# A change to a kernel

A Trainium2 kernel in raw Bass for eight cores. Each change is traced through the code before it is run; then its result is given, and at the end why.

## The inputs

From the reference program:

~~~python
kernel_name = 'mk_conv_seq_d1_conv_nchw256_8d740e'
_drawn_inputs = setup_inputs
def setup_inputs(seed: int = 0):
    np.random.seed(seed)
    _w = jnp.asarray
    def _rec_inputs():
        import jax
        import jax.numpy as jnp
        _gk = jax.random.key(seed)
        x = -0.0002091 + 1 * jax.random.normal(jax.random.fold_in(_gk, 1), (32, 256, 56, 56), jnp.float32)
        return x
    x = _rec_inputs()
    def _L0_conv_setup():
        import jax, jax.numpy as jnp
        import numpy as np
        B, C, H, W = (32, 256, 56, 56)
        WS = 7
        NH = 4
        DH = 64
        CMID = 256
        EPS = 1e-05
        def _depthwise(x, w):
            return jax.lax.conv_general_dilated(x, w, window_strides=(1, 1), padding='SAME', feature_group_count=x.shape[1], dimension_numbers=('NCHW', 'OIHW', 'NCHW'))
        key = jax.random.key(seed)
        ks = jax.random.split(key, 12)
        return {'x': jax.random.normal(ks[0], (B, C, H, W), jnp.float32), 'bn_gamma': jnp.ones((C,), jnp.float32), 'bn_beta': jnp.zeros((C,), jnp.float32), 'bn_mean': jnp.zeros((C,), jnp.float32), 'bn_var': jnp.ones((C,), jnp.float32), 'w_qk': jax.random.normal(ks[1], (2 * C, C), jnp.float32) * 0.05, 'w_v': jax.random.normal(ks[2], (CMID, C), jnp.float32) * 0.05, 'w_conv3': jax.random.normal(ks[3], (CMID, 1, 3, 3), jnp.float32) * 0.1, 'w_conv5': jax.random.normal(ks[4], (CMID, 1, 5, 5), jnp.float32) * 0.1, 'w_conv7': jax.random.normal(ks[5], (CMID, 1, 7, 7), jnp.float32) * 0.1, 'attn_w': jax.random.uniform(ks[6], (1, CMID, 1, 1), jnp.float32), 'c3_w': jax.random.uniform(ks[7], (1, CMID, 1, 1), jnp.float32), 'c5_w': jax.random.uniform(ks[8], (1, CMID, 1, 1), jnp.float32), 'c7_w': jax.random.uniform(ks[9], (1, CMID, 1, 1), jnp.float32), 'w_proj': jax.random.normal(ks[10], (C, CMID), jnp.float32) * 0.05}
    _L0_conv_all = _L0_conv_setup()
    _L0_conv_in = {k: v for k, v in _L0_conv_all.items() if k in ('bn_gamma', 'bn_beta', 'bn_mean', 'bn_var', 'w_qk', 'w_v', 'w_conv3', 'w_conv5', 'w_conv7', 'attn_w', 'c3_w', 'c5_w', 'c7_w', 'w_proj', )}
    del _L0_conv_all
    return {
        "x": x,
        "L0_conv_bn_gamma": _L0_conv_in["bn_gamma"],
        "L0_conv_bn_beta": _L0_conv_in["bn_beta"],
        "L0_conv_bn_mean": _L0_conv_in["bn_mean"],
        "L0_conv_bn_var": _L0_conv_in["bn_var"],
        "L0_conv_w_qk": _L0_conv_in["w_qk"],
        "L0_conv_w_v": _L0_conv_in["w_v"],
        "L0_conv_w_conv3": _L0_conv_in["w_conv3"],
        "L0_conv_w_conv5": _L0_conv_in["w_conv5"],
        "L0_conv_w_conv7": _L0_conv_in["w_conv7"],
        "L0_conv_attn_w": _L0_conv_in["attn_w"],
        "L0_conv_c3_w": _L0_conv_in["c3_w"],
        "L0_conv_c5_w": _L0_conv_in["c5_w"],
        "L0_conv_c7_w": _L0_conv_in["c7_w"],
        "L0_conv_w_proj": _L0_conv_in["w_proj"],
    }
def setup_inputs(seed=0):
    import zlib
    import numpy as np
    out = dict(_drawn_inputs(seed))
    spreads = {'L0_conv_bn_gamma': (1.0, 0.2),
     'L0_conv_bn_beta': (0.0, 0.1),
     'L0_conv_bn_mean': (0.0, 0.1),
     'L0_conv_bn_var': (1.0, 0.2)}
    factors = {}
    for name, (base, spread) in spreads.items():
        noise = np.random.default_rng([zlib.crc32(name.encode()), seed]).standard_normal(out[name].shape)
        drawn = base * np.exp(spread * noise) if base else spread * noise
        out[name] = jnp.asarray(drawn.astype(out[name].dtype))
    for name, factor in factors.items():
        out[name] = (out[name] * factor).astype(out[name].dtype)
    return out
~~~

## The kernel

This version passes the check below. Parts that the changes do not touch are left out, as marked.

~~~python
from contextlib import ExitStack
import concourse.bass as bass
from concourse import mybir
ALU = mybir.AluOpType
ACT = mybir.ActivationFunctionType
F32 = mybir.dt.float32
F16 = mybir.dt.float16
AX_X = mybir.AxisListType.X
NCORES = 8
P = 128
WS = 7
T = WS * WS
DH = 64
EPS = 1e-5
def window_attention_block(nc, x, w_qk_t, w_v_t, w_proj_t, bn, taps_in, out):
    B, C, HW = x.shape
    H = W = 56
    N1, N2 = H // WS, W // WS
    KC = C // P
    ROW = N2 * T
    PAD = ROW + DH - T
    PAIRS = N2 // 2
    CP = P
    T2 = 2 * T
    BANK = 512
    WB = BANK // P
    NW = N1 * N2
    CB = BANK // NW
    CSTEPS = CP // (2 * CB)
    YW = 4
    SCALE = float(DH) ** -0.5
    G2 = 13
    UP = 64.0
    UP_OUT = 8.0
    PASSES = ((0, 0), (0, 1), (1, 0))
    NP = len(PASSES)
    QUARTERS = ((0, 0), (1, 1), (0, 1), (1, 0))
    TAP_GROUPS = -(-T // WB)
    WARM_UP = 28
    ctx = ExitStack()
    with ctx:
        def sb(name, shape, dt=F32):
            return ctx.enter_context(nc.sbuf_tensor(name, shape, dt))
        def sem(name):
            return ctx.enter_context(nc.semaphore(name))
        ps = ctx.enter_context(nc.psum_tensor("ps", [P, 8, BANK], F32))
        QKB, VB, SB, OB = 0, 2, 4, 6
        QK_ORDER = (2, 3, 0, 1)
        CONVB, CONVB_LAST = (QKB, SB, QKB, SB, OB, QKB, OB, SB), (QKB, SB, VB, QKB, SB, VB, OB, SB)
        CTB = (OB, QKB)
        def conv_banks(i):
            return CONVB if i + 1 < B else CONVB_LAST
        xb = sb("xb", [P, 2, KC, HW])
        xf = sb("xf", [P, 2, KC, ROW])
        xn = sb("xn", [P, 2, 2, KC, N2, DH], F16)
        q = sb("q", [P, 2, KC, PAD], F16)
        k = sb("k", [P, 2, KC, ROW], F16)
        kd_flat = sb("kd", [P, 2 * KC * 2 * ROW], F16)
        vc = sb("vc", [P, NW * CP])
        O = sb("O", [P, 2, N1, ROW])
        taps = sb("taps", [P, 2 * CP * T2 + P - T2], F16)
        Pn = sb("Pn", [P, PAIRS, KC, 2, T])
        ph = sb("ph", [P, 2, 2, PAIRS // 2, KC, 2, DH], F16)
        pt = sb("pt", [P, 2, 2 * PAIRS * KC // 2, P], F16)
        xc_flat = sb("xc", [P, 2 * 2 * 2 * ROW], F16)
        mx = sb("mx", [P, 2, N2])
        sm = sb("sm", [P, 2, N2])
        rs = sb("rs", [P, 2, N2])
        wqk = sb("wqk", [P, 2, KC, 2 * C], F16)
        wv = sb("wv", [P, 2, KC, 2, CP], F16)
        wp = sb("wp", [P, 2, 2, C], F16)
        ident = sb("ident", [P, P])
        zero = sb("zero", [P, 1])
        bnp = sb("bnp", [P, 4, KC])
        bna = sb("bna", [P, 5, KC])
        consts = sb("consts", [P, 2, KC])
        aw = sb("aw", [P, 2])
        ones = sb("ones", [P, 1])
        warm = sb("warm", [P, 1])
        kd = kd_flat[:].rearrange("p (e u o w t) -> p u o e w t", u=2, o=KC, e=2, t=T)
        kd_rows = kd_flat[:].rearrange("p (e u o t) -> p e u o t", u=2, o=KC, e=2)
        xc = xc_flat[:].rearrange("p (u r e t) -> p u r e t", u=2, r=2, e=2)
        NS, NF = WS * G2 * WS, 2 * C
        shift = xc_flat[0:T, 0:NS].rearrange("p (c a b) -> p c a b", a=G2, b=WS)
        weff_flat = xc_flat[0:T, NS:NS + NF].rearrange("p (u c) -> p u c", u=2)
        weff = xc_flat[0:T, NS:NS + NF].rearrange("p (u o e d) -> p u o e d", u=2, o=KC, e=2)
        stage, used = O[:].rearrange("p e r t -> p (e r t)"), [0]
        def staged(n, parts=P):
            used[0] += n
            return stage[0:parts, used[0] - n:used[0]]
        NQ, NV = KC * 2 * C, KC * 2 * CP
        w_in = staged(NQ + NV + 2 * C)
        NK = KC * (T + 25 + 9 + 3) + 2
# ... lines 94 to 105 left out
        pads_zero = sem("pads_zero")
# ... lines 107 to 128 left out
        x_second = sem("x_second_rows_loaded")
        x_loaded = sem("x_loaded")
        stored = sem("stored")
        xf_ready = sem("xf_ready")
        xn_hi = sem("xn_hi")
        xn_lo = sem("xn_lo")
        qk_done = sem("qk_done")
        qk_hi = sem("qk_hi")
        qk_lo = sem("qk_lo")
        k_spread = sem("k_spread")
        v_done = sem("v_done")
        v_hi = sem("v_hi")
        v_lo = sem("v_lo")
        s_done = sem("s_done")
        max_ready = sem("max_ready")
        s_read = sem("s_read")
        exp_ready = sem("exp_ready")
        sum_ready = sem("sum_ready")
        rec_ready = sem("rec_ready")
        p_ready = sem("p_ready")
        p_hi = sem("p_hi")
        p_lo = sem("p_lo")
        p_turned = sem("p_turned")
        pv_done = sem("pv_done")
        o_read = sem("o_read")
        conv_done = sem("conv_done")
# ... lines 155 to 162 left out
        res_done = sem("res_done")
        R1, R2, R4 = N1, 2 * N1, 4 * N1
        C2 = 2 * CSTEPS
        XC_POOL = 5
        XC_VECTOR = N1 - XC_POOL
        def xc_pool(i):
            return XC_POOL if i + 1 < B else 0
        x_v = x.rearrange("b (k p) n -> b p k n", p=P)
        out_v = out.rearrange("b (k p) n -> b p k n", p=P)
        def rows_of(t, lo, hi, a=slice(0, WS)):
            return t.rearrange("p (a i w) -> p a i w", a=WS, i=N1)[:, a, lo:hi]
        EARLY, LATE = 2 * KC, KC
        def pixels(t, r):
            v = t.rearrange("p (a i b j) -> p i j a b", a=WS, i=N1, b=WS, j=N2)
            return v[:, r]
        def tokens(t):
            return t.rearrange("p (j t) -> p j t", t=T)
        Pw = Pn[:, :, :, :, 0:T].rearrange("p (b r) o e k -> p b (r o e) k", b=2)
        S = ps[:, SB:SB + 2, 0:ROW].rearrange("p b (g k) -> p b g k", k=T)
        vq = vc[:].bitcast(F16).rearrange("p (u x c y) -> p u x c y", u=2, x=NW // YW, y=YW)
        conv = vc[0:T2].rearrange("p (h x c y) -> p h x c y", h=2, x=NW // YW, y=YW // 2)
        tap_cols = taps[:, 0:2 * CP * T2].rearrange("p (u c k) -> p u c k", u=2, c=CP)
        taps_f32 = taps[:].bitcast(F32)
        TAP_WORDS = (2 * CP * T2 + P - T2) // 2
        DVE_CLEARS, ACT_CLEARS = TAP_WORDS // 8, 2 * (TAP_WORDS // 8)
        CLEAR = TAP_WORDS // 16
        def qk_parts(u, g):
            src = ps[:, (QKB, QKB + 1, VB, VB + 1)[g], 0:ROW]
            h = QK_ORDER[g]
            return (q[:, u, h, 0:ROW] if h < KC else k[:, u, h - KC]), src
        def wqk_half(half, u):
            n = slice((1 - half) * C, (2 - half) * C)
            return wqk[:, u, :, n], w_in[:, 0:NQ].rearrange("p (k n) -> p k n", k=KC)[:, :, n]
        def window(n):
            return divmod(n, YW)
        def v_parts(u, r, b):
            x0 = (r % N1 * N2 + b * WB) // YW
            bank = (VB if r == N1 else QKB) + b
            return [(vq[:, u, x0 + x],
                     ps[:, bank, x * YW * CP:(x + 1) * YW * CP].rearrange("p (y c) -> p c y", y=YW))
                    for x in range(WB // YW)]
        def v_head(u, n, ob):
            x, y = window(n)
            return vq[:, u, x, ob * DH:(ob + 1) * DH, y]
        def p_split(u, b):
            return ph[:, b, u, :, :, :, 0:T].rearrange("p r o e k -> p (r o e) k")
        def conv_part(i, s, b):
            cps = slice((2 * s + b) * CB, (2 * s + b + 1) * CB)
            return conv[:, :, :, cps], ps[0:T2, conv_banks(i)[s] + b].rearrange("p (n h x y) -> p h x n y", n=CB, h=2, y=YW // 2)
        def tap_part(g, u, e):
            n = min(WB, T - g * WB)
            return (tap_cols[DH * e:DH * e + T, u, :, T * e + g * WB:T * e + g * WB + n],
                    ps[DH * e:DH * e + T, SB + u, 0:n * P].rearrange("p (k c) -> p c k", k=n))
        TAPS_BY_ROW = (0, 0, 2, 4, 6, 8, 10, 12, TAP_GROUPS)
        SCORES_BY_ROW = (0, 8, 12)
        SHIFT_ROWS, SUM_ROWS = (2, 3), (5, 6)
        CONV_BEFORE, CONV_BEFORE_LAST = 2, 3
        LOAD_ROWS, STORE_ROWS = range(2, 2 + EARLY), range(2 + EARLY, 2 + EARLY + KC)
        HALF = N1 // 2
        STORES = 2 * KC
        TAPS_IN_ROW = [range(*TAPS_BY_ROW[r:r + 2]) for r in range(N1)]
        block = ctx.enter_context(nc.Block())
        @block.sync
        def _(sp):
            def load(n, kc, lo, hi, a=slice(0, WS)):
                sp.dma_start(rows_of(xb[:, n % 2, kc], lo, hi, a),
                             rows_of(x_v[n][:, kc], lo, hi, a)).then_inc(x_loaded, 16)
            def store(n, kc, lo, hi):
                sp.dma_start(rows_of(out_v[n][:, kc], lo, hi), rows_of(xb[:, n % 2, kc], lo, hi)).then_inc(stored, 16)
            sp.dma_start(bnp[:], bn).then_inc(bn_loaded, 16)
            for kc in range(KC):
                sp.dma_start(rows_of(xb[:, 0, kc], 0, 1), rows_of(x_v[0][:, kc], 0, 1)).then_inc(x_first, 16)
            sp.dma_start(w_in[:, 0:NQ], w_qk_t).then_inc(wqk_loaded, 16)
            sp.dma_start(k_in, taps_in).then_inc(loads, 16)
            sp.dma_start(w_in[:, NQ:NQ + NV], w_v_t).then_inc(wv_loaded, 16)
            for kc in range(KC):
                sp.dma_start(rows_of(xb[:, 0, kc], 1, 4), rows_of(x_v[0][:, kc], 1, 4)).then_inc(x_second, 16)
            def spread_k(i, r):
                sp.wait_ge(qk_lo, i * R4 + 4 * r + KC)
                for e in range(2):
                    p = slice(DH * e, DH * (e + 1))
                    sp.dma_start(kd_rows[p, e], k[p]).then_inc(k_spread, 16)
            def turn_p(i, r):
                for b in range(2):
                    sp.wait_ge(p_lo, i * R2 + 2 * r + b + 1)
                    if r or i:
                        sp.wait_ge(pv_done, i * R1 + r)
                    sp.dma_start_transpose(pt[:, b], ph[:, b].rearrange("p u r o e k -> p (u r o e k)")).then_inc(
                        p_turned, 16)
            spread_k(0, 0)
            sp.dma_start(w_in[:, NQ + NV:], w_proj_t).then_inc(wp_loaded, 16)
            for kc in range(KC):
                sp.dma_start(rows_of(xb[:, 0, kc], 4, N1), rows_of(x_v[0][:, kc], 4, N1)).then_inc(x_loaded, 16)
            for i in range(B):
                for r in range(1, N1 + 1):
                    if i + 1 < B and r in LOAD_ROWS:
                        sp.wait_ge(s_done, i * R2 + 2 * r)
                        if i and r == LOAD_ROWS[0]:
                            sp.wait_ge(stored, (i * STORES - KC) * 16)
                        kc, part = divmod(r - LOAD_ROWS[0], 2)
                        load(i + 1, kc, 0, HALF, (slice(0, WS // 2), slice(WS // 2, WS))[part])
                    elif i and r in STORE_ROWS:
                        sp.wait_ge(s_done, i * R2 + 2 * r)
                        store(i - 1, r - STORE_ROWS[0], HALF, N1)
                    if r < N1 or i + 1 < B:
                        spread_k(i, r)
                    if i == 0 or r > 1:
                        turn_p(i, r - 1)
                if i + 1 < B:
                    if i:
                        sp.wait_ge(stored, i * STORES * 16)
                    for kc in range(KC):
                        load(i + 1, kc, HALF, N1)
                    sp.wait_ge(res_done, (i + 1) * R2 + 2 * HALF)
                    for kc in range(KC):
                        store(i, kc, 0, HALF)
                    turn_p(i, N1)
            last, cuts = B - 1, (0, 5, N1)
            for lo, hi in zip(cuts, cuts[1:]):
                for kc in range(KC):
                    sp.wait_ge(res_done, B * R2 + 2 * (hi - 1) + kc + 1)
                    sp.dma_start(rows_of(out_v[last][:, kc], lo, hi),
                                 rows_of(xb[:, last % 2, kc], lo, hi)).then_inc(stored, 16)
            sp.wait_ge(stored, (last * STORES + KC * (len(cuts) - 1)) * 16)
        @block.gpsimd
        def _(pool):
            nc.gpsimd.memset(zero[:], 0.0).then_inc(pads_zero, 1)
            nc.gpsimd.memset(ident[:], 0.0).then_inc(pool_chain, 1)
            nc.gpsimd.memset(ones[:], 1.0).then_inc(pool_chain, 1)
            nc.gpsimd.memset(shift_f32, 0.0).then_inc(pool_chain, 1)
            pool.wait_ge(pool_chain, 3)
            nc.gpsimd.affine_select(out=ident[:], in_=ident[:], compare_op=ALU.not_equal, fill=1.0, base=0,
                                    pattern=[[-1, P]], channel_multiplier=1).then_inc(ident_ready, 1)
            nc.gpsimd.memset(xn[:].rearrange("p u b k j t -> p (u b k j) t")[:, :, T:], 0.0).then_inc(pads_zero, 1)
            nc.gpsimd.memset(q[:].rearrange("p u o t -> p (u o) t")[:, :, ROW:], 0.0).then_inc(pads_zero, 1)
            nc.gpsimd.memset(kd_flat[:].bitcast(F32), 0.0).then_inc(pads_zero, 1)
            nc.gpsimd.memset(ph[:].rearrange("p b u r o e k -> p (b u r o e) k")[:, :, T:], 0.0).then_inc(pads_zero, 1)
            R = WS // 2
            for b_out in range(WS):
                lo, hi = max(0, b_out - R), min(WS, b_out + R + 1)
                mid = shift_f32[:, b_out, R:R + WS, lo:hi]
                m = nc.gpsimd.affine_select(out=mid, in_=mid, compare_op=ALU.not_equal, fill=1.0,
                                            base=-(lo - b_out + R), pattern=[[-WS, WS], [-1, hi - lo]],
                                            channel_multiplier=1)
            m.then_inc(shift_drawn, 1)
            def merge_taps():
                steps = [3]
                pool.wait_ge(loads, 16)
                def then(ins):
                    steps[0] += 1
                    ins.then_inc(pool_chain, 1)
                    pool.wait_ge(pool_chain, steps[0])
                def weight(w, n):
                    flat = w.rearrange("p o a b -> p o (a b)")
                    then(nc.gpsimd.tensor_tensor(flat, flat, cw[:, n].unsqueeze(2).broadcast_to(list(flat.shape)),
                                                 ALU.mult))
                weight(w7, 0)
# ... lines 320 to 325 left out
                one = w7[:, :, WS // 2, WS // 2]
                nc.gpsimd.tensor_tensor(one, one, ones[:].broadcast_to([P, KC]), ALU.add).then_inc(weff_ready, 1)
            def clear_taps(lo, hi):
                for at in range(lo, hi, CLEAR):
                    m = nc.gpsimd.memset(taps_f32[:, at:min(at + CLEAR, hi)], 0.0)
                m.then_inc(taps_zero, 1)
# ... lines 332 to 336 left out
            def split_xn(i, r):
                if r >= 2:
                    pool.wait_ge(v_done, i * R2 + 2 * (r - 1))
                    pool.wait_ge(qk_done, i * R4 + 4 * (r - 1))
                pool.wait_ge(xf_ready, KC * (i * R1 + r + 1))
                whole = xf[:, r % 2].rearrange("p k (j t) -> p k j t", t=T)
                high, low = (xn[:, u, r % 2, :, :, 0:T] for u in range(2))
                nc.gpsimd.tensor_tensor(high, whole, ones[:].unsqueeze(2).unsqueeze(3).broadcast_to([P, KC, N2, T]),
                                        ALU.mult).then_inc(xn_hi, 1)
                pool.wait_ge(xn_hi, i * R1 + r)
                nc.gpsimd.tensor_tensor(low, whole, high, ALU.subtract).then_inc(xn_lo, 1)
            def normalise_p(i, r):
                for b in range(2):
                    pool.wait_ge(rec_ready, i * R2 + 2 * r + b + 1)
                    nc.gpsimd.tensor_tensor(Pw[:, b], Pw[:, b], rs[:, b].unsqueeze(2).broadcast_to([P, N2, T]),
                                            ALU.mult).then_inc(p_ready, 1)
            def p_low(i, r):
                for b in range(2):
                    pool.wait_ge(p_hi, i * R2 + 2 * r + b + 1)
                    nc.gpsimd.tensor_tensor(p_split(1, b), Pw[:, b], p_split(0, b), ALU.subtract).then_inc(p_lo, 1)
            def xc_low(i, r):
                for b in range(2 if r < xc_pool(i) else 1):
                    t = slice(b * WB * T, (b + 1) * WB * T)
                    pool.wait_ge(xc_hi, i * R2 + 2 * r + b + 1)
                    nc.gpsimd.tensor_tensor(xc[:, 1, r % 2, :, t], O[:, :, r, t], xc[:, 0, r % 2, :, t],
                                            ALU.subtract).then_inc(xc_lo, 1)
# ... lines 363 to 380 left out
        def _(pe):
            def transpose_weff():
                pe.wait_ge(weff_ready, 1)
                for ob in range(KC):
                    m = nc.tensor.transpose(ps[0:T, SB, ob * P:(ob + 1) * P],
                                            w7[:, ob].rearrange("p a b -> p (a b)"), ident[:])
                m.then_inc(weff_t_done, 1)
            def build_taps(r, g):
                pe.wait_ge(shift_ready, 1)
                pe.wait_ge(weff_lo, 1)
                if g:
                    pe.wait_ge(taps_hi, g)
                    pe.wait_ge(taps_lo, g)
                pe.wait_ge(s_read, 2 * r)
                for k in range(g * WB, min(g * WB + WB, T)):
                    a, b = k // WS, k % WS
# ... lines 397 to 403 left out
            def project_qk(i, r, groups):
                pe.wait_ge(xn_lo, i * R1 + r + 1)
                for g in groups:
                    if r and g < 2:
                        pe.wait_ge(v_lo, i * R2 + 2 * (r - 1) + g + 1)
                    elif r == 1:
                        pe.wait_ge(res_done, (i + 1) * R2)
                    if r and g >= 2:
                        pe.wait_ge(qk_lo, i * R4 + 4 * (r - 1) + g + 1)
                    h = QK_ORDER[g]
                    for n, (u, v) in enumerate(PASSES):
                        for kc in range(KC):
                            m = nc.tensor.matmul(tokens(qk_parts(0, g)[1]), wqk[:, u, kc, h * P:(h + 1) * P],
                                                 xn[:, v, r % 2, kc, :, 0:T], start=(n == 0 and kc == 0),
                                                 stop=(n == NP - 1 and kc == KC - 1))
                    m.then_inc(qk_done, 1)
            def project_v(i, r, b):
                pe.wait_ge(xn_lo, i * R1 + r + 1)
                pe.wait_ge(qk_lo, i * R4 + 4 * r + b + 1 + (KC if r == N1 else 0))
                bank = (VB if r == N1 else QKB) + b
                for j in range(b * WB, (b + 1) * WB):
                    for n, (u, v) in enumerate(PASSES):
                        for kc in range(KC):
                            for e in range(2):
                                m = nc.tensor.matmul(ps[DH * e:DH * (e + 1), bank, j % WB * CP:(j % WB + 1) * CP],
                                                     xn[:, u, r % 2, kc, j], wv[:, v, kc, e],
                                                     start=(n == 0 and kc == 0), stop=(n == NP - 1 and kc == KC - 1))
                m.then_inc(v_done, 1)
            def scores_start(i, r):
                pe.wait_ge(qk_lo, i * R4 + 4 * (r + 1))
                pe.wait_ge(k_spread, (i * R1 + r + 1) * 2 * 16)
                if i == 0 and r == 0:
                    pe.wait_ge(weff_lo, 1)
                if i == 0 and r < N1:
                    pe.wait_ge(taps_hi, TAPS_BY_ROW[r + 1])
                    pe.wait_ge(taps_lo, TAPS_BY_ROW[r + 1])
            def scores(i, r, g):
                p, ob, w = g // 4, g // 2 % 2, g % 2
                t = (2 * p + w) * T
                b, s = p // 2, (p % 2 * KC + ob) * T2
                if r and g % N2 == 0:
                    pe.wait_ge(s_read, i * R2 + 2 * (r - 1) + b + 1)
                for n, (u, v) in enumerate(PASSES):
                    m = nc.tensor.matmul(tokens(ps[DH * w:DH * (w + 1), SB + b, s:s + T2]), q[:, u, ob, t:t + DH],
                                         kd[:, v, ob, :, 2 * p + w], start=(n == 0), stop=(n == NP - 1))
                if g % N2 == N2 - 1:
                    m.then_inc(s_done, 1)
            def all_scores(i, r):
                scores_start(i, r)
                for g in range(2 * N2):
                    scores(i, r, g)
            def attend(i, r):
                pe.wait_ge(p_turned, (i * R1 + r + 1) * 2 * 16)
                pe.wait_ge(v_lo, i * R2 + 2 * (r + 1))
                if r:
                    pe.wait_ge(o_read, i * R2 + 2 * r)
                for j in range(N2):
                    for n, (u, v) in enumerate(PASSES):
                        for e, ob in QUARTERS:
                            rows = slice(DH * e, DH * (e + 1))
                            g, at = j // 2 % 2 * KC + ob, j % 2 * DH
                            m = nc.tensor.matmul(ps[DH * ob:DH * (ob + 1), OB + e, j * T:(j + 1) * T],
                                                 v_head(u, r * N2 + j, ob)[rows],
                                                 pt[rows, j // WB, v * PAIRS * KC // 2 + g, at:at + T],
                                                 start=(n == 0), stop=(n == NP - 1))
                m.then_inc(pv_done, 1)
            def convolve_bank(i, s, b):
                banks = conv_banks(i)
                first = banks[s]
                if s == 0 and b == 0:
                    pe.wait_ge(v_lo, (i + 1) * R2)
                before = max((n for n in range(s) if banks[n] == first), default=None)
                if before is not None:
                    pe.wait_ge((conv_read, conv_read_b)[b], i * CSTEPS + before + 1)
                elif first == SB:
                    pe.wait_ge(s_read, (i + 1) * R2)
                elif first in (QKB, VB) and i + 1 < B:
                    pe.wait_ge(qk_lo, (i + 1) * R4 + 4 * (first == VB) + 2 * (first == QKB))
                elif first == OB:
                    pe.wait_ge(o_read, (i + 1) * R2)
                for n8 in range(CB):
                    cp = (2 * s + b) * CB + n8
                    for n, (u, v) in enumerate(PASSES):
                        at = (u * CP + cp) * T2
                        to = ps[:, first + b, n8 * NW:(n8 + 1) * NW].rearrange("p (h x y) -> p x h y", h=2, y=YW // 2)
                        m = nc.tensor.matmul(to, taps[:, at:at + P],
                                             vq[:, v, :, cp].rearrange("p x (h y) -> p x h y", h=2), start=(n == 0), stop=(n == NP - 1))
                m.then_inc(conv_done, 1)
            def convolve(i, steps):
                for s in steps:
                    for b in range(2):
                        convolve_bank(i, s, b)
            def transpose_conv(i, r):
                if r == 0:
                    pe.wait_ge(conv_read, (i + 1) * CSTEPS)
                    pe.wait_ge(conv_read_b, (i + 1) * CSTEPS)
                for j in range(N2):
                    if r >= 2 and j % WB == 0:
                        pe.wait_ge(xcs_ready, i * R2 + 2 * (r - 2) + j // WB + 1)
                    x, y = window(r * N2 + j)
                    m = nc.tensor.transpose(ps[:, CTB[r % 2] + j // WB, j % WB * T2:(j % WB + 1) * T2],
                                            conv[:, y // 2, x, :, y % 2], ident[0:T2, 0:T2])
                    if j % WB == WB - 1:
                        m.then_inc(ct_done, 1)
            def project_out(i, r):
                by_vector = max(r + 1 - xc_pool(i), 0)
                pe.wait_ge(xc_lo, i * (R2 - XC_VECTOR) + 2 * (r + 1) - by_vector)
                if by_vector:
                    pe.wait_ge(xc_lo_b, i * XC_VECTOR + by_vector)
                if i == 0 and r == 0:
                    pe.wait_ge(weights_lo, 2)
                for ob in range(KC):
                    if r:
                        pe.wait_ge(res_done, (i + 1) * R2 + 2 * (r - 1) + ob + 1)
                    elif i + 1 < B:
                        pe.wait_ge(v_lo, (i + 1) * R2 + ob + 1)
                    for n, (u, v) in enumerate(PASSES):
                        for e in range(2):
                            m = nc.tensor.matmul(ps[:, VB + ob, 0:ROW], wp[:, u, e, ob * P:(ob + 1) * P],
                                                 xc[:, v, r % 2, e], start=(n == 0 and e == 0),
                                                 stop=(n == NP - 1 and e == 1))
                    m.then_inc(proj_done, 1)
            pe.wait_ge(ident_ready, 1)
            pe.wait_ge(bn_ready, 1)
            for _ in range(WARM_UP):
                nc.tensor.transpose(ps[:, OB, 0:P], ident[:], ident[:])
            pe.wait_ge(pads_zero, 5)
            for half in range(2):
                pe.wait_ge(wqk_lo, half + 1)
                project_qk(0, 0, (2 * half, 2 * half + 1))
            transpose_weff()
            pe.wait_ge(weights_lo, 1)
            for b in range(2):
                project_v(0, 0, b)
            all_scores(0, 0)
            for i in range(B):
                ahead = i + 1 < B
                for r in range(1, N1 + 1):
                    taps_here = TAPS_IN_ROW[r] if i == 0 and r < N1 else ()
                    before = 0 if r < N1 else CONV_BEFORE if ahead else CONV_BEFORE_LAST
                    if r < N1 or ahead:
                        project_qk(i, r, (0, 1))
                    if r >= 2:
# ... lines 547 to 566 left out
                convolve(i, range(before, CSTEPS))
                transpose_conv(i, 0)
                transpose_conv(i, 1)
                if ahead:
                    scores_start(i, N1)
                for r in range(N1):
                    if r + 2 < N1:
                        transpose_conv(i, r + 2)
                    if ahead:
                        for g in range(*(SCORES_BY_ROW + (2 * N2,) * N1)[r:r + 2]):
                            scores(i, N1, g)
                    project_out(i, r)
        @block.scalar
        def _(act):
            act.wait_ge(var_ready, 1)
            nc.scalar.activation(bna[:, 1], bna[:, 0], ACT.Sqrt).then_inc(root_ready, 1)
            act.wait_ge(pads_zero, 1)
            nc.scalar.activation(warm[:], zero[:], ACT.Exp)
            nc.scalar.copy(taps_f32[:, DVE_CLEARS:DVE_CLEARS + ACT_CLEARS],
                           zero[:].broadcast_to([P, ACT_CLEARS])).then_inc(taps_zero, 1)
            act.wait_ge(bn_ready, 1)
            def normalise(i, r, halves=range(KC)):
                image = i + r // N1
                if image == 0 and r == 0:
                    act.wait_ge(x_first, 16 * KC)
                elif image == 0 and r == 1:
                    act.wait_ge(x_second, 16 * KC)
                elif image == 0 and r == 4:
                    act.wait_ge(x_loaded, 16 * KC)
                elif r == N1:
                    act.wait_ge(x_loaded, (image * (EARLY + LATE)) * 16)
                elif image and r == HALF:
                    act.wait_ge(x_loaded, (KC + image * (EARLY + LATE)) * 16)
                if r >= 2:
                    act.wait_ge(xn_lo, i * R1 + r - 1)
                for kc in halves:
                    nc.scalar.activation(
                        xf[:, r % 2, kc].rearrange("p (j a b) -> p j a b", a=WS, b=WS),
                        pixels(xb[:, image % 2, kc], r % N1), ACT.Identity,
                        bias=bna[:, 3, kc:kc + 1], scale=bna[:, 2, kc:kc + 1]).then_inc(xf_ready, 1)
            def qk_high(i, r, groups):
                if r and 0 in groups:
                    act.wait_ge(s_done, i * R2 + 2 * r)
                for g in groups:
                    act.wait_ge(qk_done, i * R4 + 4 * r + g + 1)
                    nc.scalar.mul(*qk_parts(0, g), 1.0 / UP).then_inc(qk_hi, 1)
            def v_high(i, r, banks=range(2)):
                for b in banks:
                    if r == N1 and b == 0:
                        act.wait_ge(ct_done, i * R2 + 2)
                    act.wait_ge(v_done, i * R2 + 2 * r + b + 1)
                    for dst, src in v_parts(0, r, b):
                        m = nc.scalar.mul(dst, src, 1.0 / UP)
                    m.then_inc(v_hi, 1)
            def exponentials(i, r, halves=range(2)):
                for b in halves:
                    act.wait_ge(s_read, i * R2 + 2 * r + b + 1)
                    nc.scalar.activation(Pw[:, b], Pw[:, b], ACT.Exp, scale=SCALE).then_inc(exp_ready, 1)
            def p_high(i, r):
                for b in range(2):
                    act.wait_ge(p_ready, i * R2 + 2 * r + b + 1)
                    if r or i:
                        act.wait_ge(p_turned, (i * R1 + r) * 2 * 16)
                    nc.scalar.copy(p_split(0, b), Pw[:, b]).then_inc(p_hi, 1)
            def read_o(i, r):
                act.wait_ge(pv_done, i * R1 + r + 1)
                for e in range(2):
                    nc.scalar.mul(O[:, e, r], ps[:, OB + e, 0:ROW], aw[:, e:e + 1]).then_inc(o_read, 1)
            def read_conv(i, s):
                if s == 0:
                    act.wait_ge(pv_done, (i + 1) * R1)
                act.wait_ge(conv_done, i * C2 + 2 * s + 1)
                nc.scalar.mul(*conv_part(i, s, 0), 1.0 / (UP * UP_OUT)).then_inc(conv_read, 1)
            def xc_high(i, r):
                if r >= 2:
                    act.wait_ge(proj_done, i * R2 + 2 * (r - 1))
                for b in range(2):
                    act.wait_ge(xcs_ready, i * R2 + 2 * r + b + 1)
                    t = slice(b * WB * T, (b + 1) * WB * T)
                    nc.scalar.copy(xc[:, 0, r % 2, :, t], O[:, :, r, t]).then_inc(xc_hi, 1)
            def read_taps(g):
                act.wait_ge(taps_done, g + 1)
                for e in range(2):
                    m = nc.scalar.copy(*tap_part(g, 0, e))
                m.then_inc(taps_hi, 1)
            normalise(0, 0)
            act.wait_ge(wqk_loaded, 16)
            for half in range(2):
                nc.scalar.mul(*wqk_half(half, 0), UP).then_inc(wqk_hi, 1)
            act.wait_ge(wv_loaded, 16)
            nc.scalar.mul(wv[:, 0].rearrange("p k e n -> p (k e n)"), w_in[:, NQ:NQ + NV], UP).then_inc(weights_hi, 1)
            act.wait_ge(shift_drawn, 1)
            nc.scalar.copy(shift, shift_f32).then_inc(shift_ready, 1)
            act.wait_ge(pads_zero, 5)
            qk_high(0, 0, (0, 1))
            normalise(0, 1)
            qk_high(0, 0, (2, 3))
            act.wait_ge(weff_t_done, 1)
            nc.scalar.mul(weff_flat[:, 0], ps[0:T, SB, 0:C], UP).then_inc(weff_hi, 1)
            act.wait_ge(loads, 16)
            nc.scalar.mul(aw[:], aw_in, 1.0 / UP_OUT).then_inc(aw_ready, 1)
            v_high(0, 0)
            normalise(0, 2)
            for i in range(B):
                ahead = i + 1 < B
                for r in range(1, N1 + 1):
                    taps_here = TAPS_IN_ROW[r] if i == 0 and r < N1 else ()
                    if i == 0 or r > 1:
                        exponentials(i, r - 1)
                    if r < N1 or ahead:
                        qk_high(i, r, (0, 1))
                    if i == 0 and r == 1:
# ... lines 679 to 719 left out
        def _(dve):
            steps = [0]
            def then(ins):
                steps[0] += 1
                ins.then_inc(chain, 1)
                dve.wait_ge(chain, steps[0])
# ... lines 726 to 741 left out
            def low(dst, whole, scale, high):
                return nc.vector.scalar_tensor_tensor(out=dst, in0=whole, scalar=scale, in1=high, op0=ALU.mult,
                                                      op1=ALU.subtract)
            def weights_low(n):
                w, cols, up = ((wv, slice(NQ, NQ + NV), UP), (wp, slice(NQ + NV, NQ + NV + 2 * C), UP_OUT))[n]
                dve.wait_ge(weights_hi, n + 1)
                names = "abc"[:len(w.shape) - 2]
                flat = f"p {' '.join(names)} -> p ({' '.join(names)})"
                low(w[:, 1].rearrange(flat), w_in[:, cols], up, w[:, 0].rearrange(flat)).then_inc(weights_lo, 1)
# ... lines 751 to 764 left out
            def qk_low(i, r, groups):
                for g in groups:
                    dve.wait_ge(qk_hi, i * R4 + 4 * r + g + 1)
                    low(*qk_parts(1, g), 1.0 / UP, qk_parts(0, g)[0]).then_inc(qk_lo, 1)
            def v_low(i, r, banks=range(2)):
                for b in banks:
                    dve.wait_ge(v_hi, i * R2 + 2 * r + b + 1)
                    for (dst, src), (high, _) in zip(v_parts(1, r, b), v_parts(0, r, b)):
                        m = low(dst, src, 1.0 / UP, high)
                    m.then_inc(v_lo, 1)
            def softmax_shift(i, r, halves=range(2)):
                for b in halves:
                    n = i * R2 + 2 * r + b + 1
                    dve.wait_ge(s_done, n)
                    nc.vector.tensor_reduce(mx[:, b], S[:, b], AX_X, ALU.max).then_inc(max_ready, 1)
                    dve.wait_ge(max_ready, n)
                    if r or i:
                        dve.wait_ge(p_lo, n - 2)
                    nc.vector.tensor_tensor(Pw[:, b], S[:, b], mx[:, b].unsqueeze(2).broadcast_to([P, N2, T]),
                                            ALU.subtract).then_inc(s_read, 1)
            def softmax_sum(i, r, halves=range(2)):
                for b in halves:
                    n = i * R2 + 2 * r + b + 1
                    dve.wait_ge(exp_ready, n)
                    nc.vector.tensor_reduce(sm[:, b], Pw[:, b], AX_X, ALU.add).then_inc(sum_ready, 1)
                    dve.wait_ge(sum_ready, n)
                    nc.vector.reciprocal(rs[:, b], sm[:, b]).then_inc(rec_ready, 1)
            def read_conv(i, s):
                if s == 0:
                    dve.wait_ge(pv_done, (i + 1) * R1)
                dve.wait_ge(conv_done, i * C2 + 2 * s + 2)
                dst, src = conv_part(i, s, 1)
                nc.vector.tensor_scalar(dst, src, 1.0 / (UP * UP_OUT), None, ALU.mult).then_inc(conv_read_b, 1)
            def combine(i, r):
                if r == 0:
                    dve.wait_ge(o_read, (i + 1) * R2)
                for b in range(2):
                    dve.wait_ge(ct_done, i * R2 + 2 * r + b + 1)
                    t = slice(b * WB * T, (b + 1) * WB * T)
                    o = O[:, :, r, t].rearrange("p e (j q) -> p e j q", q=T)
                    nc.vector.tensor_tensor(
                        o, ps[:, CTB[r % 2] + b, 0:WB * T2].rearrange("p (j e q) -> p e j q", j=WB, e=2), o,
                        ALU.add).then_inc(xcs_ready, 1)
            def xc_low(i, r):
                t = slice(WB * T, 2 * WB * T)
                dve.wait_ge(xc_hi, i * R2 + 2 * r + 2)
                nc.vector.tensor_tensor(xc[:, 1, r % 2, :, t], O[:, :, r, t], xc[:, 0, r % 2, :, t],
                                        ALU.subtract).then_inc(xc_lo_b, 1)
            def residual(i, r):
                for ob in range(KC):
                    dve.wait_ge(proj_done, i * R2 + 2 * r + ob + 1)
                    px = pixels(xb[:, i % 2, ob], r)
                    nc.vector.tensor_tensor(px, ps[:, VB + ob, 0:ROW].rearrange("p (j a b) -> p j a b", a=WS, b=WS),
                                            px, ALU.add).then_inc(res_done, 1)
            def read_taps(g):
                dve.wait_ge(taps_done, g + 1)
                for e in range(2):
                    m = nc.vector.tensor_copy(*tap_part(g, 1, e))
                m.then_inc(taps_lo, 1)
# ... lines 824 to 826 left out
            dve.wait_ge(weff_hi, 1)
            low(weff_flat[:, 1], ps[0:T, SB, 0:C], UP, weff_flat[:, 0]).then_inc(weff_lo, 1)
            v_low(0, 0)
            softmax_shift(0, 0)
# ... lines 831 to 871 left out
def kernel(x, L0_conv_bn_gamma, L0_conv_bn_beta, L0_conv_bn_mean, L0_conv_bn_var, L0_conv_w_qk, L0_conv_w_v,
# ... lines 873 to 878 left out
    B, C, H, W = x.shape
    KC = C // P
    BC = B // NCORES
    def halves(a):
        a = np.asarray(a)
        return np.ascontiguousarray(np.moveaxis(a.reshape(KC, P, *a.shape[1:]), 0, 1))
# ... lines 885 to 900 left out
    args = [nc.dram_tensor(f"in_{n}", a.shape, mybir.dt.from_np(a.dtype), kind="ExternalInput").ap()
            for n, a in arrays.items()]
    out = nc.dram_tensor("out_x", (BC, C, H * W), F32, kind="ExternalOutput").ap()
# ... lines 904 to 909 left out
~~~

## The check

Each version is built for the chip and then run in the instruction-level simulator with its race detector on. The run must end, and the outputs must be finite and agree with the reference within bounds. A version can fail by a data race, a semaphore race, a deadlock, NaN or inf, wrong values, a read of memory that it has not written, or a refusal by the build. The simulator fills memory that was never written with NaN and refuses most reads of bytes that still belong to an earlier tile.

## Change 1, to the kernel above

~~~diff
--- before.py
+++ after.py
@@ -55,13 +55,12 @@
         xn = sb("xn", [P, 2, 2, KC, N2, DH], F16)
         q = sb("q", [P, 2, KC, PAD], F16)
         k = sb("k", [P, 2, KC, ROW], F16)
-        kd_flat = sb("kd", [P, 2 * KC * 2 * ROW], F16)
         vc = sb("vc", [P, NW * CP])
         O = sb("O", [P, 2, N1, ROW])
         taps = sb("taps", [P, 2 * CP * T2 + P - T2], F16)
         Pn = sb("Pn", [P, PAIRS, KC, 2, T])
-        ph = sb("ph", [P, 2, 2, PAIRS // 2, KC, 2, DH], F16)
-        pt = sb("pt", [P, 2, 2 * PAIRS * KC // 2, P], F16)
+        ph = sb("ph", [P, 2, PAIRS, KC, 2, DH], F16)
+        pt = sb("pt", [P, 2, PAIRS * KC, P], F16)
         xc_flat = sb("xc", [P, 2 * 2 * 2 * ROW], F16)
         mx = sb("mx", [P, 2, N2])
         sm = sb("sm", [P, 2, N2])
@@ -77,8 +76,6 @@
         aw = sb("aw", [P, 2])
         ones = sb("ones", [P, 1])
         warm = sb("warm", [P, 1])
-        kd = kd_flat[:].rearrange("p (e u o w t) -> p u o e w t", u=2, o=KC, e=2, t=T)
-        kd_rows = kd_flat[:].rearrange("p (e u o t) -> p e u o t", u=2, o=KC, e=2)
         xc = xc_flat[:].rearrange("p (u r e t) -> p u r e t", u=2, r=2, e=2)
         NS, NF = WS * G2 * WS, 2 * C
         shift = xc_flat[0:T, 0:NS].rearrange("p (c a b) -> p c a b", a=G2, b=WS)
@@ -135,7 +132,6 @@
         qk_done = sem("qk_done")
         qk_hi = sem("qk_hi")
         qk_lo = sem("qk_lo")
-        k_spread = sem("k_spread")
         v_done = sem("v_done")
         v_hi = sem("v_hi")
         v_lo = sem("v_lo")
@@ -177,7 +173,7 @@
             return v[:, r]
         def tokens(t):
             return t.rearrange("p (j t) -> p j t", t=T)
-        Pw = Pn[:, :, :, :, 0:T].rearrange("p (b r) o e k -> p b (r o e) k", b=2)
+        Pw = Pn[:].rearrange("p r o e k -> p e (r o) k")
         S = ps[:, SB:SB + 2, 0:ROW].rearrange("p b (g k) -> p b g k", k=T)
         vq = vc[:].bitcast(F16).rearrange("p (u x c y) -> p u x c y", u=2, x=NW // YW, y=YW)
         conv = vc[0:T2].rearrange("p (h x c y) -> p h x c y", h=2, x=NW // YW, y=YW // 2)
@@ -205,7 +201,7 @@
             x, y = window(n)
             return vq[:, u, x, ob * DH:(ob + 1) * DH, y]
         def p_split(u, b):
-            return ph[:, b, u, :, :, :, 0:T].rearrange("p r o e k -> p (r o e) k")
+            return ph[:, u, :, :, b, 0:T].rearrange("p r o k -> p (r o) k")
         def conv_part(i, s, b):
             cps = slice((2 * s + b) * CB, (2 * s + b + 1) * CB)
             return conv[:, :, :, cps], ps[0:T2, conv_banks(i)[s] + b].rearrange("p (n h x y) -> p h x n y", n=CB, h=2, y=YW // 2)
@@ -214,7 +210,7 @@
             return (tap_cols[DH * e:DH * e + T, u, :, T * e + g * WB:T * e + g * WB + n],
                     ps[DH * e:DH * e + T, SB + u, 0:n * P].rearrange("p (k c) -> p c k", k=n))
         TAPS_BY_ROW = (0, 0, 2, 4, 6, 8, 10, 12, TAP_GROUPS)
-        SCORES_BY_ROW = (0, 8, 12)
+        SCORES_BY_ROW = (0, 4, 6)
         SHIFT_ROWS, SUM_ROWS = (2, 3), (5, 6)
         CONV_BEFORE, CONV_BEFORE_LAST = 2, 3
         LOAD_ROWS, STORE_ROWS = range(2, 2 + EARLY), range(2 + EARLY, 2 + EARLY + KC)
@@ -237,19 +233,13 @@
             sp.dma_start(w_in[:, NQ:NQ + NV], w_v_t).then_inc(wv_loaded, 16)
             for kc in range(KC):
                 sp.dma_start(rows_of(xb[:, 0, kc], 1, 4), rows_of(x_v[0][:, kc], 1, 4)).then_inc(x_second, 16)
-            def spread_k(i, r):
-                sp.wait_ge(qk_lo, i * R4 + 4 * r + KC)
-                for e in range(2):
-                    p = slice(DH * e, DH * (e + 1))
-                    sp.dma_start(kd_rows[p, e], k[p]).then_inc(k_spread, 16)
             def turn_p(i, r):
-                for b in range(2):
-                    sp.wait_ge(p_lo, i * R2 + 2 * r + b + 1)
-                    if r or i:
-                        sp.wait_ge(pv_done, i * R1 + r)
-                    sp.dma_start_transpose(pt[:, b], ph[:, b].rearrange("p u r o e k -> p (u r o e k)")).then_inc(
+                if r or i:
+                    sp.wait_ge(pv_done, i * R1 + r)
+                for u, split in enumerate((p_hi, p_lo)):
+                    sp.wait_ge(split, i * R2 + 2 * (r + 1))
+                    sp.dma_start_transpose(pt[:, u], ph[:, u].rearrange("p r o e k -> p (r o e k)")).then_inc(
                         p_turned, 16)
-            spread_k(0, 0)
             sp.dma_start(w_in[:, NQ + NV:], w_proj_t).then_inc(wp_loaded, 16)
             for kc in range(KC):
                 sp.dma_start(rows_of(xb[:, 0, kc], 4, N1), rows_of(x_v[0][:, kc], 4, N1)).then_inc(x_loaded, 16)
@@ -257,6 +247,8 @@
                 for r in range(1, N1 + 1):
                     if i + 1 < B and r in LOAD_ROWS:
                         sp.wait_ge(s_done, i * R2 + 2 * r)
+                        if r == LOAD_ROWS[0]:
+                            sp.wait_ge(x_loaded, (KC + i * (EARLY + LATE)) * 16)
                         if i and r == LOAD_ROWS[0]:
                             sp.wait_ge(stored, (i * STORES - KC) * 16)
                         kc, part = divmod(r - LOAD_ROWS[0], 2)
@@ -264,8 +256,6 @@
                     elif i and r in STORE_ROWS:
                         sp.wait_ge(s_done, i * R2 + 2 * r)
                         store(i - 1, r - STORE_ROWS[0], HALF, N1)
-                    if r < N1 or i + 1 < B:
-                        spread_k(i, r)
                     if i == 0 or r > 1:
                         turn_p(i, r - 1)
                 if i + 1 < B:
@@ -295,8 +285,7 @@
                                     pattern=[[-1, P]], channel_multiplier=1).then_inc(ident_ready, 1)
             nc.gpsimd.memset(xn[:].rearrange("p u b k j t -> p (u b k j) t")[:, :, T:], 0.0).then_inc(pads_zero, 1)
             nc.gpsimd.memset(q[:].rearrange("p u o t -> p (u o) t")[:, :, ROW:], 0.0).then_inc(pads_zero, 1)
-            nc.gpsimd.memset(kd_flat[:].bitcast(F32), 0.0).then_inc(pads_zero, 1)
-            nc.gpsimd.memset(ph[:].rearrange("p b u r o e k -> p (b u r o e) k")[:, :, T:], 0.0).then_inc(pads_zero, 1)
+            nc.gpsimd.memset(ph[:].rearrange("p u r o e k -> p (u r o e) k")[:, :, T:], 0.0).then_inc(pads_zero, 1)
             R = WS // 2
             for b_out in range(WS):
                 lo, hi = max(0, b_out - R), min(WS, b_out + R + 1)
@@ -431,26 +420,26 @@
                 m.then_inc(v_done, 1)
             def scores_start(i, r):
                 pe.wait_ge(qk_lo, i * R4 + 4 * (r + 1))
-                pe.wait_ge(k_spread, (i * R1 + r + 1) * 2 * 16)
                 if i == 0 and r == 0:
                     pe.wait_ge(weff_lo, 1)
                 if i == 0 and r < N1:
                     pe.wait_ge(taps_hi, TAPS_BY_ROW[r + 1])
                     pe.wait_ge(taps_lo, TAPS_BY_ROW[r + 1])
             def scores(i, r, g):
-                p, ob, w = g // 4, g // 2 % 2, g % 2
-                t = (2 * p + w) * T
-                b, s = p // 2, (p % 2 * KC + ob) * T2
-                if r and g % N2 == 0:
-                    pe.wait_ge(s_read, i * R2 + 2 * (r - 1) + b + 1)
+                p, ob = divmod(g, KC)
+                if r and g == 0:
+                    pe.wait_ge(s_read, i * R2 + 2 * r)
                 for n, (u, v) in enumerate(PASSES):
-                    m = nc.tensor.matmul(tokens(ps[DH * w:DH * (w + 1), SB + b, s:s + T2]), q[:, u, ob, t:t + DH],
-                                         kd[:, v, ob, :, 2 * p + w], start=(n == 0), stop=(n == NP - 1))
-                if g % N2 == N2 - 1:
-                    m.then_inc(s_done, 1)
+                    for e, w in QUARTERS:
+                        rows, t = slice(DH * e, DH * (e + 1)), (2 * p + w) * T
+                        m = nc.tensor.matmul(ps[DH * w:DH * (w + 1), SB + e, g * T:(g + 1) * T],
+                                             q[rows, u, ob, t:t + DH], k[rows, v, ob, t:t + T],
+                                             start=(n == 0), stop=(n == NP - 1))
+                        if g == PAIRS * KC - 1 and n == NP - 1 and w != e:
+                            m.then_inc(s_done, 1)
             def all_scores(i, r):
                 scores_start(i, r)
-                for g in range(2 * N2):
+                for g in range(PAIRS * KC):
                     scores(i, r, g)
             def attend(i, r):
                 pe.wait_ge(p_turned, (i * R1 + r + 1) * 2 * 16)
@@ -461,10 +450,10 @@
                     for n, (u, v) in enumerate(PASSES):
                         for e, ob in QUARTERS:
                             rows = slice(DH * e, DH * (e + 1))
-                            g, at = j // 2 % 2 * KC + ob, j % 2 * DH
+                            g, at = j // 2 * KC + ob, j % 2 * DH
                             m = nc.tensor.matmul(ps[DH * ob:DH * (ob + 1), OB + e, j * T:(j + 1) * T],
                                                  v_head(u, r * N2 + j, ob)[rows],
-                                                 pt[rows, j // WB, v * PAIRS * KC // 2 + g, at:at + T],
+                                                 pt[rows, v, g, at:at + T],
                                                  start=(n == 0), stop=(n == NP - 1))
                 m.then_inc(pv_done, 1)
             def convolve_bank(i, s, b):
@@ -527,7 +516,7 @@
             pe.wait_ge(bn_ready, 1)
             for _ in range(WARM_UP):
                 nc.tensor.transpose(ps[:, OB, 0:P], ident[:], ident[:])
-            pe.wait_ge(pads_zero, 5)
+            pe.wait_ge(pads_zero, 4)
             for half in range(2):
                 pe.wait_ge(wqk_lo, half + 1)
                 project_qk(0, 0, (2 * half, 2 * half + 1))
@@ -573,7 +562,7 @@
                     if r + 2 < N1:
                         transpose_conv(i, r + 2)
                     if ahead:
-                        for g in range(*(SCORES_BY_ROW + (2 * N2,) * N1)[r:r + 2]):
+                        for g in range(*(SCORES_BY_ROW + (PAIRS * KC,) * N1)[r:r + 2]):
                             scores(i, N1, g)
                     project_out(i, r)
         @block.scalar
@@ -657,7 +646,7 @@
             nc.scalar.mul(wv[:, 0].rearrange("p k e n -> p (k e n)"), w_in[:, NQ:NQ + NV], UP).then_inc(weights_hi, 1)
             act.wait_ge(shift_drawn, 1)
             nc.scalar.copy(shift, shift_f32).then_inc(shift_ready, 1)
-            act.wait_ge(pads_zero, 5)
+            act.wait_ge(pads_zero, 4)
             qk_high(0, 0, (0, 1))
             normalise(0, 1)
             qk_high(0, 0, (2, 3))
~~~

### Trace

1. Hunks in order.
- `kd_flat`, `kd`, `kd_rows` and semaphore `k_spread` go.
- `ph` becomes `[P, u, PAIRS, KC, e, DH]`, and `pt` becomes `[P, u, 8, P]`.
- `Pw` and `p_split` now split by head half e instead of by pair group.
- `SCORES_BY_ROW` becomes (0, 4, 6).
- SP: `spread_k` and its calls are removed, `turn_p` transposes per u, and a wait on `x_loaded` is added.
- Pool: one memset fewer on `pads_zero`. The PE and ACT waits go from 5 to 4.
- PE: `scores` uses four 64x64 quarters into banks SB+e. `attend` indexes `pt[rows, v, g, ...]`.

2. Sizes. `ph` was 2·2·2·2·2·64 = 2048 elements and is 2·4·2·2·64 = 2048. `pt` stays at 2·8·128. The removed `kd` held 3136 fp16, 6272 bytes, which is 196·32. Later addresses therefore keep their residue modulo 32, so the 32-byte alignment for the DMA transpose is unchanged.

3. Score values. For g = 2p+ob, the quarter (e, w) contracts rows 64e..64e+63 of `q[rows, u, ob, t:t+DH]` with `k[rows, v, ob, t:t+T]`. It writes partitions 64w.., bank SB+e, columns 49g..49g+48. The last window has t = 343, and 343+64 = 407 = PAD, so the zeroed q pads cover it. For k, 343+49 = 392 = ROW, in bounds. `S` is `p b (g k)` with b = e, and `Pw` is `p e (r o) k`, so both give [P, 2, 8, 49] with g = (r, o). Max and sum run over k alone, one head and one window: correct.

4. Does the start flag destroy a partial sum? For each g, n=0 starts (bank 4, quadrants 0-1), (bank 5, quadrants 2-3), (bank 4, quadrants 2-3) and (bank 5, quadrants 0-1), four separate zero regions. Then n=1 and 2 accumulate. Each bank × quadrant has one open group, and g+1 starts after g is complete. The Trainium skill's PSUM page says two TensorE writes from different row tiles into one bank collide. Here row tile e writes only bank SB+e, so they stay apart.

5. `s_done`. Increments come at g=7, n=2, w != e: first (0,1), then (1,0). After (0,1), bank 4 has both its w halves, because (0,0) precedes it. After (1,0), bank 5 is complete. The tensor engine page states that matmuls complete in program order. DVE waits `i*R2 + 2*r + b + 1` and reads bank b: row 0 waits 1 and 2, row 7 of image 0 waits 15 and 16. It may read bank 4 while PE finishes bank 5, which is a different bank.

6. Refill of banks 4 and 5. `if r and g == 0` waits `s_read` 2r, both halves of the previous row. At r=0 of image 0, `weff_lo` covers the weff transpose. Taps are covered by `taps_hi`/`taps_lo` in `scores_start`. For row N1, `transpose_conv(i, 0)` waits `conv_read` and `conv_read_b` at (i+1)·8, which ends all convolution use of SB.

7. PE now reads `k` directly. Can ACT overwrite it? `qk_high` for row r waits `s_done` at i*R2+2r before its groups. Row 1 of image 0 waits 2, all of row 0's scores. Row 1 of image 1 waits 18, nine rows. `qk_low` follows `qk_hi`. Reading is guarded by `qk_lo` at 4(r+1), and each `qk_lo` follows its `qk_hi`. Nothing is open on q or k.

8. Transposes. `ph[:, u]` as (r o e k) is 1024 columns. Block g = (r, o) is 128 wide, so destination partition is 64e+key, matching `pt[rows, v, g, at:at+T]` with g = j//2·KC+ob and at = 64·(j%2). That is the pair and window of step 3. Key rows 49-63 come from the zeroed ph pads.

9. The u=0 transpose waits only `p_hi`, not Pool's `p_lo`. Are Pool's pads visible? ACT waits `pads_zero` 4 before its first `qk_high`, and every `p_hi` follows in ACT's order. The count is zero, xn, q, ph = 4, so both waits are reachable and include ph.

10. Overwrites of `ph` and `pt`. `p_high` at row r waits `p_turned` (i·8+r)·32, both earlier transposes. No row-r transpose can add to that sum, since the first needs `p_hi` 2(r+1), beyond those waits. Pool's `p_low` waits `p_hi`, inheriting this. `pt` is rewritten after `pv_done` i·8+r, once for both DMAs. `attend` waits (i·8+r+1)·32, the full sum of both.

11. Removed `qk_lo` waits on SP may have ordered `x_loaded`. At image 0, ACT waits 32 for row 4. The early loads now follow SP's own wait on (2+0)·16 = 32, so they cannot fill that wait. At i=1, SP waits 128 = (2+6)·16 before the image 2 loads, matching ACT's wait at `r == HALF`. Both are sums of SP's own earlier loads, so no cycle forms.

12. The wait at `r == N1` needs 96 while two late loads may follow. Previously `spread_k(0, 8)` held SP until row 8 was projected. Now `turn_p(0, 7)` precedes the late loads and needs both `p_hi` of row 7. In ACT's iteration r=8, `exponentials(0, 7)` is followed by printed `qk_high(i, r, (0, 1))`. Its `qk_done` depends on `normalise(0, 8)`, which passed the 96 wait. `p_high(7)` depends on that exponential, so it should sit after this line; its call is left out. On that reading the late increments come after the 96 wait, and i=1 (192) follows the same pattern.

13. SP's other waits. The w_proj load targets its own part of `w_in`, and moving it earlier overwrites nothing the printed lines use. Buffer reuse in `xb` is still guarded by `stored` (i·4−2)·16 and i·4·16. Stores of image i−1 at rows 6 and 7 follow `s_done`, after PE waited `res_done` in `project_qk(i, 1)`. The `(i+1)*R2` offset there agrees with SP's own `res_done` waits, so the counts share a base set in unseen lines.

14. `SCORES_BY_ROW + (8,)*8` gives ranges 0-4, 4-6, 6-8 and then empty: all eight g, the same fractions as before. But the first `s_done` of row N1 now comes at r=2, formerly r=0. Could DVE's first half at `SHIFT_ROWS[0]` = 2 block PE? PE's r=2 scores need `combine(i, 2)`, residual row 0 and `xc_lo` row 1. If the shift stands after `combine(i, 2)` in DVE's iteration 2, all are available. The DVE loop is left out, so this order cannot be confirmed, and a cycle would need the shift to stand before that combine.

15. Weighing. Values, banks, pads and counts agree. The riskiest new access is PE's direct read of `k` against ACT's rewrite, closed by `act.wait_ge(s_done, i * R2 + 2 * r)`. The added `x_loaded` wait and `turn_p` replace the ordering that `spread_k` gave. What remains is the unseen DVE placement in step 14, a possible hang. The forecast is a pass.

Verdict before the run: it passes the check (chance of passing: 86 in 100).

### Result

The version passed the check. It also gave the right result on a Trainium2 chip.

## Why change 1 passed

A near version failed with a semaphore race:

~~~text
SemaphoreRace: Activation (I-14153) waits for semaphore $129 x_loaded >= 32, which can be met by SP (I-61) (incremented it to 16), SP (I-62) (incremented it to 32) and also by SP (I-62) (incremented it to 32), SP (I-68) (incremented it to 48): on hardware the wait may pass after either.
~~~

From that version to this one:

~~~diff
--- before.py
+++ after.py
@@ -248,4 +248,6 @@
                     if i + 1 < B and r in LOAD_ROWS:
                         sp.wait_ge(s_done, i * R2 + 2 * r)
+                        if r == LOAD_ROWS[0]:
+                            sp.wait_ge(x_loaded, (KC + i * (EARLY + LATE)) * 16)
                         if i and r == LOAD_ROWS[0]:
                             sp.wait_ge(stored, (i * STORES - KC) * 16)
~~~

The weakest place is `x_loaded`. `normalise(0, 4)` waits for 32, meant as the two loads of rows 4 to 7 of image 0. SP's early loads of image 1 raise the same semaphore, after only `s_done`, which covers rows already scored. The near version's message says this: the Activation wait can be met by I-61 and I-62, or by I-62 and I-68, with I-61 still missing. ACT could then read `xb` rows that have not landed.

In this version `sp.wait_ge(x_loaded, (KC + i * (EARLY + LATE)) * 16)` holds SP until all its earlier loads have counted: 32 at i=0, 128 at i=1. The next load can no longer help fill ACT's wait.

In the passing kernel the cover likely came from `spread_k(0, 1)`. Those DMAs were issued after the row 4 loads. Row 1's scores waited for `k_spread`, and the DMA page says a semaphore increment lands after every earlier write of that engine. So `s_done` of 4 implied the loads were in. Reading `k` directly removed that link. The rule that full counts alone prove landing, and that loads in flight on one semaphore can fill each other's wait, is from the DMA page and the message.

The trace in hindsight. The forecast was right. Step 11 decided it: it found that SP's wait of 32 at i=0 and 128 at i=1 stops the early loads from filling ACT's wait. Step 11 only guessed that removed `qk_lo` waits "may have ordered" the loads; those waits follow projected k blocks, and the `k_spread` completions are the likelier cover. Steps 12, 13 and 14 rested on left-out lines: where `p_high` is called, the base of `res_done`, and where the DVE shift stands. The pass settles these for the simulator, and the chip run gave the right result, so the possible hang of step 14 did not occur.

To carry over. When a change removes DMAs whose completion fed a compute chain, check whether that completion also proved earlier loads of the same queue landed before later loads raise the same semaphore.
